# Second convolution: node-row load narrowed to two of the three T1 parts, node input moved from the Vector to the Scalar engine, convolution arena repacked

A Trainium2 kernel in raw Bass, reviewed for correctness before it was run.

## The reference

~~~python
import numpy as np
import jax
import jax.numpy as jnp
def _softmax(x, axis=-1):
    return jax.nn.softmax(x, axis=axis)
def _gelu(x):
    return jax.nn.gelu(x, approximate=True)
def _silu(x):
    return jax.nn.silu(x)
def _sigmoid(x):
    return jax.nn.sigmoid(x)
def _layernorm(x, axis=-1, eps=1e-05):
    m = jnp.mean(x, axis=axis, keepdims=True)
    v = jnp.var(x, axis=axis, keepdims=True)
    return (x - m) / jnp.sqrt(v + eps)
def _scatter_add(tgt, idx, src, axis=0):
    return tgt.at[idx].add(src)
def _segment_sum(src, seg, n):
    return jax.ops.segment_sum(src, seg, n)
kernel_name = 'mk_gnn_preln_d2_gnn_r64_03459a'
def setup_inputs(seed: int=0):
    np.random.seed(seed)
    _w = jnp.asarray
    def _rec_inputs():
        import jax
        import jax.numpy as jnp
        _gk = jax.random.key(seed)
        x = -0.0005121 + 1.001 * jax.random.normal(jax.random.fold_in(_gk, 1), (50000, 64), jnp.float32)
        src = jax.random.randint(jax.random.fold_in(_gk, 2), (25000,), 0, 50000, jnp.int32)
        dst = jax.random.randint(jax.random.fold_in(_gk, 3), (25000,), 0, 50000, jnp.int32)
        _o = jnp.argsort(dst, stable=True)
        src = src[_o]
        dst = dst[_o]
        edge_attr_2 = jax.random.uniform(jax.random.fold_in(_gk, 12), (25000, 2), jnp.float32, 0.0, 1)
        edge_attr_3 = 0.00117183 + 1.0004 * jax.random.normal(jax.random.fold_in(_gk, 13), (25000, 3), jnp.float32)
        return (x, src, dst, edge_attr_2, edge_attr_3)
    x, src, dst, edge_attr_2, edge_attr_3 = _rec_inputs()
    def _L0_gnn_setup():
        import jax, jax.numpy as jnp
        import numpy as np
        K = 5
        def spline_conv(x, edge_index, pseudo, W, root, bias):
            N = x.shape[0]
            src, dst = (edge_index[0], edge_index[1])
            xk = jnp.einsum('ni,kio->nko', x, W)
            v = pseudo * (K - 1)
            bot = jnp.floor(v)
            frac = v - bot
            bot = bot.astype(jnp.int32)
            msg = jnp.zeros((src.shape[0], W.shape[2]), dtype=x.dtype)
            for s0 in (0, 1):
                for s1 in (0, 1):
                    b0 = frac[:, 0] if s0 else 1.0 - frac[:, 0]
                    b1 = frac[:, 1] if s1 else 1.0 - frac[:, 1]
                    basis = b0 * b1
                    idx = jnp.clip(bot[:, 0] + s0, 0, K - 1) + K * jnp.clip(bot[:, 1] + s1, 0, K - 1)
                    msg = msg + basis[:, None] * xk[src, idx]
            agg = jax.ops.segment_max(msg, dst, num_segments=N)
            agg = jnp.where(jnp.isfinite(agg), agg, jnp.zeros_like(agg))
            return agg + x @ root + bias
        key = jax.random.key(seed)
        ks = jax.random.split(key, 8)
        N, E, C = (50000, 25000, 64)
        Cin = C
        s = 1.0 / np.sqrt(25 * Cin)
        return {'x': jax.random.normal(ks[0], (N, C), dtype=jnp.float32), 'edge_index': jax.random.randint(ks[1], (2, E), 0, N, dtype=jnp.int32), 'edge_attr': jax.random.uniform(ks[2], (E, 2), dtype=jnp.float32), 'W1': jax.random.normal(ks[3], (25, C, C), dtype=jnp.float32) * s, 'root1': jax.random.normal(ks[4], (C, C), dtype=jnp.float32) / np.sqrt(C), 'bias1': jnp.zeros((C,), dtype=jnp.float32), 'W2': jax.random.normal(ks[5], (25, C, C), dtype=jnp.float32) * s, 'root2': jax.random.normal(ks[6], (C, C), dtype=jnp.float32) / np.sqrt(C), 'bias2': jnp.zeros((C,), dtype=jnp.float32)}
    _L0_gnn_all = _L0_gnn_setup()
    _L0_gnn_in = {k: v for k, v in _L0_gnn_all.items() if k in ('W1', 'root1', 'bias1', 'W2', 'root2', 'bias2')}
    del _L0_gnn_all
    def _L1_gnn_setup():
        import jax, jax.numpy as jnp
        import numpy as np
        M = 50000
        E = 12500
        C_IN = 64
        C_OUT = 64
        DIM = 3
        RADIUS = 1.0
        EPS = 1e-05
        def layer_norm(x, g, b):
            mu = jnp.mean(x, axis=-1, keepdims=True)
            var = jnp.mean((x - mu) ** 2, axis=-1, keepdims=True)
            return (x - mu) * jax.lax.rsqrt(var + EPS) * g + b
        key = jax.random.key(seed)
        ks = jax.random.split(key, 12)
        inv = 1.0 / np.sqrt(C_OUT)
        return {'source': jax.random.randint(ks[0], (E,), 0, M), 'target': jax.random.randint(ks[1], (E,), 0, M), 'features': jax.random.normal(ks[2], (M, C_IN), dtype=jnp.float32), 'hood_coords': jax.random.normal(ks[3], (E, DIM), dtype=jnp.float32), 'Wd1': jax.random.normal(ks[4], (DIM, C_OUT), dtype=jnp.float32) / np.sqrt(DIM), 'bd1': jnp.zeros((C_OUT,), jnp.float32), 'g1': jnp.ones((C_OUT,), jnp.float32), 'b1': jnp.zeros((C_OUT,), jnp.float32), 'Wd2': jax.random.normal(ks[5], (C_OUT, C_OUT), dtype=jnp.float32) * inv, 'bd2': jnp.zeros((C_OUT,), jnp.float32), 'g2': jnp.ones((C_OUT,), jnp.float32), 'b2': jnp.zeros((C_OUT,), jnp.float32), 'W1': jax.random.normal(ks[6], (C_IN, C_OUT), dtype=jnp.float32) / np.sqrt(C_IN), 'W2': jax.random.normal(ks[7], (C_IN, C_OUT), dtype=jnp.float32) / np.sqrt(C_IN), 'W3': jax.random.normal(ks[8], (C_IN, C_OUT), dtype=jnp.float32) / np.sqrt(C_IN)}
    _L1_gnn_all = _L1_gnn_setup()
    _L1_gnn_in = {k: v for k, v in _L1_gnn_all.items() if k in ('Wd1', 'bd1', 'g1', 'b1', 'Wd2', 'bd2', 'g2', 'b2', 'W1', 'W2', 'W3')}
    del _L1_gnn_all
    return {'x': x, 'src': src, 'dst': dst, 'edge_attr_2': edge_attr_2, 'edge_attr_3': edge_attr_3, 'L0_gnn_W1': _L0_gnn_in['W1'], 'L0_gnn_root1': _L0_gnn_in['root1'], 'L0_gnn_bias1': _L0_gnn_in['bias1'], 'L0_gnn_W2': _L0_gnn_in['W2'], 'L0_gnn_root2': _L0_gnn_in['root2'], 'L0_gnn_bias2': _L0_gnn_in['bias2'], 'L1_gnn_Wd1': _L1_gnn_in['Wd1'], 'L1_gnn_bd1': _L1_gnn_in['bd1'], 'L1_gnn_g1': _L1_gnn_in['g1'], 'L1_gnn_b1': _L1_gnn_in['b1'], 'L1_gnn_Wd2': _L1_gnn_in['Wd2'], 'L1_gnn_bd2': _L1_gnn_in['bd2'], 'L1_gnn_g2': _L1_gnn_in['g2'], 'L1_gnn_b2': _L1_gnn_in['b2'], 'L1_gnn_W1': _L1_gnn_in['W1'], 'L1_gnn_W2': _L1_gnn_in['W2'], 'L1_gnn_W3': _L1_gnn_in['W3']}
def reference(x, src, dst, edge_attr_2, edge_attr_3, L0_gnn_W1, L0_gnn_root1, L0_gnn_bias1, L0_gnn_W2, L0_gnn_root2, L0_gnn_bias2, L1_gnn_Wd1, L1_gnn_bd1, L1_gnn_g1, L1_gnn_b1, L1_gnn_Wd2, L1_gnn_bd2, L1_gnn_g2, L1_gnn_b2, L1_gnn_W1, L1_gnn_W2, L1_gnn_W3):
    import jax
    import jax.numpy as jnp
    def _L0_gnn_ref(x, edge_index, edge_attr, W1, root1, bias1, W2, root2, bias2):
        import jax, jax.numpy as jnp
        import numpy as np
        K = 5
        def spline_conv(x, edge_index, pseudo, W, root, bias):
            N = x.shape[0]
            src, dst = (edge_index[0], edge_index[1])
            xk = jnp.einsum('ni,kio->nko', x, W)
            v = pseudo * (K - 1)
            bot = jnp.floor(v)
            frac = v - bot
            bot = bot.astype(jnp.int32)
            msg = jnp.zeros((src.shape[0], W.shape[2]), dtype=x.dtype)
            for s0 in (0, 1):
                for s1 in (0, 1):
                    b0 = frac[:, 0] if s0 else 1.0 - frac[:, 0]
                    b1 = frac[:, 1] if s1 else 1.0 - frac[:, 1]
                    basis = b0 * b1
                    idx = jnp.clip(bot[:, 0] + s0, 0, K - 1) + K * jnp.clip(bot[:, 1] + s1, 0, K - 1)
                    msg = msg + basis[:, None] * xk[src, idx]
            agg = jax.ops.segment_max(msg, dst, num_segments=N)
            agg = jnp.where(jnp.isfinite(agg), agg, jnp.zeros_like(agg))
            return agg + x @ root + bias
        h = jax.nn.relu(spline_conv(x, edge_index, edge_attr, W1, root1, bias1))
        out = spline_conv(h, edge_index, edge_attr, W2, root2, bias2)
        return out
    def _L1_gnn_ref(source, target, features, hood_coords, Wd1, bd1, g1, b1, Wd2, bd2, g2, b2, W1, W2, W3):
        import jax, jax.numpy as jnp
        import numpy as np
        M = 50000
        E = 12500
        C_IN = 64
        C_OUT = 64
        DIM = 3
        RADIUS = 1.0
        EPS = 1e-05
        def layer_norm(x, g, b):
            mu = jnp.mean(x, axis=-1, keepdims=True)
            var = jnp.mean((x - mu) ** 2, axis=-1, keepdims=True)
            return (x - mu) * jax.lax.rsqrt(var + EPS) * g + b
        m = features.shape[0]
        x = hood_coords / RADIUS
        d = jax.nn.gelu(layer_norm(x @ Wd1 + bd1, g1, b1), approximate=False)
        d = jax.nn.gelu(layer_norm(d @ Wd2 + bd2, g2, b2), approximate=False)
        w1 = features @ W1
        w2 = features @ W2
        w3 = features @ W3
        logits = w1[target] - w2[source] + d
        seg_max = jax.ops.segment_max(logits, target, num_segments=m)
        seg_max = jnp.where(jnp.isfinite(seg_max), seg_max, 0.0)
        e = jnp.exp(logits - seg_max[target])
        denom = jax.ops.segment_sum(e, target, num_segments=m)
        a = e / denom[target]
        out = jax.ops.segment_sum(a * (w3[source] + d), target, num_segments=m)
        return out
    edge_index = jnp.stack([src, dst])
    h = jnp.maximum(_layernorm(x, axis=-1), 0.0)
    x = x + _L0_gnn_ref(h, edge_index, edge_attr_2, L0_gnn_W1, L0_gnn_root1, L0_gnn_bias1, L0_gnn_W2, L0_gnn_root2, L0_gnn_bias2)
    h = jnp.maximum(_layernorm(x, axis=-1), 0.0)
    x = x + _L1_gnn_ref(src, dst, h, edge_attr_3, L1_gnn_Wd1, L1_gnn_bd1, L1_gnn_g1, L1_gnn_b1, L1_gnn_Wd2, L1_gnn_bd2, L1_gnn_g2, L1_gnn_b2, L1_gnn_W1, L1_gnn_W2, L1_gnn_W3)
    return x
_drawn_inputs = setup_inputs
def setup_inputs(seed=0):
    import zlib
    import numpy as np
    out = dict(_drawn_inputs(seed))
    spreads = {'L0_gnn_bias1': (0.0, 0.1),
     'L0_gnn_bias2': (0.0, 0.1),
     'L1_gnn_bd1': (0.0, 0.1),
     'L1_gnn_g1': (1.0, 0.2),
     'L1_gnn_b1': (0.0, 0.1),
     'L1_gnn_bd2': (0.0, 0.1),
     'L1_gnn_g2': (1.0, 0.2),
     'L1_gnn_b2': (0.0, 0.1)}
    factors = {}
    for name, (base, spread) in spreads.items():
        noise = np.random.default_rng([zlib.crc32(name.encode()), seed]).standard_normal(out[name].shape)
        drawn = base * np.exp(spread * noise) if base else spread * noise
        out[name] = jnp.asarray(drawn.astype(out[name].dtype))
    for name, factor in factors.items():
        out[name] = (out[name] * factor).astype(out[name].dtype)
    return out
~~~

## The kernel before

This version passed the check below.

Parts that the change does not touch are left out, as marked.

~~~python
from contextlib import ExitStack
import concourse.bass as bass
from concourse import mybir
F32 = mybir.dt.float32
BF16 = mybir.dt.bfloat16
I32 = mybir.dt.int32
ALU = mybir.AluOpType
ACT = mybir.ActivationFunctionType
AX = mybir.AxisListType.X
P = 128
C = 64
K = 5
TPG = 4
EG = TPG * P
NPP = 8
NG = P * NPP
KC = 3
KO = K * C
KR = 2 * K - 1
ARENA = 15200
U = 68
ROW = 3 * U
SLOTS = 4
RESTART = -(2.0 ** 127)
SKIP = 1000000.0
EPS = 1e-5
UNROLL = 4
# ... lines 28 to 67 left out
def build(nc, a, out):
    E = a["src"].shape[0]
    N = a["x"].shape[0]
    EGROUPS = -(-E // EG)
    NGROUPS = -(-N // NG)
    assert EGROUPS == NGROUPS and EGROUPS % 2 == 1
    G = EGROUPS
    TILES = G * TPG
    MT = 2 * TPG
    MG = -(-TILES // MT)
    LAYER2 = ((0, MG - 6), (MG - 6, MG))
    TAILP = (N - (NGROUPS - 1) * NG) // NPP
# ... lines 80 to 82 left out
    REST = E % P
    with ExitStack() as ctx:
        def sb(name, shape, dt=F32):
            return ctx.enter_context(nc.sbuf_tensor(name, shape, dt))
        def sem(name):
            return ctx.enter_context(nc.semaphore(name))
# ... lines 89 to 94 left out
        T1 = nc.dram_tensor("T1", (3 * N, U), F32, kind="Internal").ap()
        M2 = nc.dram_tensor("M2", (TILES * P + 1, C), F32, kind="Internal").ap()
        MT2 = nc.dram_tensor("MT2", (C, TILES * P), F32, kind="Internal").ap()
        B2 = nc.dram_tensor("B2", (TILES * P, 2 * C), F32, kind="Internal").ap()
        begins_d = nc.dram_tensor("begins_d", (TILES * P + 2,), BF16, kind="Internal").ap()
        ends_d = nc.dram_tensor("ends_d", (TILES * P,), BF16, kind="Internal").ap()
# ... lines 101 to 127 left out
        DT = sb("DT", [P, MG * MT // 2, P])
# ... lines 129 to 131 left out
        class Arena:
            def __init__(self, start=0):
                self.at = start
            def take(self, shape, dt=F32):
                n = 1
                for d in shape[1:]:
                    n *= d
                words = n // 2 if dt == BF16 else n
                v = arena[0:shape[0], self.at:self.at + words]
                self.at += words
# ... lines 142 to 151 left out
        rows_f = first.take([P, 4, 2 * P])
        rows_r = first.take([P, 2, 2 * P], BF16)
        ends_r = first.take([P, 2 * P])
        begins_r = first.take([P, 2 * P])
        ea2 = first.take([P, 2, P * 2])
        ea3 = first.take([P, 2, P * 3])
        vcol = sb("vcol", [P, 2, TILES])
        knots = sb("knots", [P, K + 1])
        mc = DT.rearrange("p t e -> p (t e)").rearrange("p (t c) -> p t c", c=C)
        mst = sb("mst", [P, 3, MG * MT])
        e3s = [sb(f"e3s{i}", [P, MT * 4]) for i in (0, 1)]
        gath = [sb(f"gath{i}", [P, TPG, 2, ROW]) for i in range(SLOTS)]
        gidx = [sb(f"gidx{i}", [P, 2 * TPG], I32) for i in range(SLOTS)]
        sidx = [sb(f"sidx{i}", [P, TPG], I32) for i in range(SLOTS)]
        srow = [sb(f"srow{i}", [P, TPG, U]) for i in range(SLOTS)]
        lnc = sb("lnc", [P, 2 * TPG, C])
        lnq = sb("lnq", [P, 2 * TPG, C])
        a0r = sb("a0r", [P, TPG, KR])
        jst = sb("jst", [P, 5, TPG + NPP])
        msg = sb("msg", [P, TPG, C])
        nhT = sb("nhT", [P, 4 * P])
        nst = sb("nst", [P, 4, NPP])
        conv_mem = Arena()
        nx = [conv_mem.take([P, NPP, U]) for _ in (0, 1)]
        nt = [conv_mem.take([P, NPP, ROW]) for _ in (0, 1)]
        no = [conv_mem.take([P, NPP, U]) for _ in (0, 1)]
        nln, nq, nh = (conv_mem.take([P, NPP, C]) for _ in range(3))
        mlp_mem = Arena(conv_mem.at)
        V = conv_mem.take([P, TPG, K * C])
        ZT = [conv_mem.take([P, K, P]) for _ in (0, 1)]
        Z = [conv_mem.take([P, TPG // 2, K * P]) for _ in (0, 1)]
        agg = [conv_mem.take([C, EG]) for _ in (0, 1)]
        ehT = conv_mem.take([P, 4 * P])
        be = [conv_mem.take([P, TPG, 2 * C]) for _ in (0, 1)]
        mx = [mlp_mem.take([P, MT * C]) for _ in (0, 1)]
        mg = [mlp_mem.take([P, MT * C]) for _ in (0, 1)]
        mq = [lnc, lnq]
        e3T = [nhT[0:4 * MT, i * P:i * P + P] for i in (0, 1)]
        att_mem = Arena()
        x1 = [att_mem.take([P, 2 * TPG, C]) for _ in range(SLOTS)]
        b2 = [att_mem.take([P, TPG, 2 * C]) for _ in (0, 1)]
        runs = [att_mem.take([C, EG]) for _ in (0, 1)]
        XR, rstd = (att_mem.take([P, EG]) for _ in (0, 1))
        pp = att_mem.take([P, EG])
        full = [att_mem.take([C, EG]) for _ in (0, 1)]
        held = [att_mem.take([P, EG + 1]) for _ in (0, 1)]
        sums = [att_mem.take([P, EG]) for _ in (0, 1)]
        rec = [att_mem.take([P, TPG, C])]
        XT = [att_mem.take([P, EG]) for _ in (0, 1)]
# ... lines 201 to 212 left out
        PREP = 10
        COLS = len(turns)
        ROW_LOADS = 16 * 19
        MLP_WEIGHTS = 16 * (2 + 1 + 2 * len(mcol))
        WEIGHTS = 16 * (2 * (K + 4) + 6)
        bank = [ctx.enter_context(nc.psum_tensor(f"bank{i}", [P, 512], F32)) for i in range(8)]
# ... lines 219 to 296 left out
        def _(sp):
# ... lines 298 to 338 left out
            def step1(g):
                if (g + 2).within(G):
# ... lines 341 to 344 left out
                    sp.sem_inc(sp_gate, 1)
                    rows, p = node_rows(a["x"], n)
                    sp.dma_start(nx[n.parity][0:p, :, 0:C], rows).then_inc(s["nload"][n.parity], 16)
                if (g + 1).within(G):
                    load_ends(s, g + 1)
                    n = g + 1
                    wait_fill(sp, s["nload"], n, 16)
                    sp.sem_inc(sp_gate, 1)
                    rows, p = node_rows(T1n, n)
                    sp.dma_start(rows[:, :, 2 * U:ROW], nx[n.parity][0:p]).then_inc(s["xstore"][n.parity], 16)
                if g.within(G):
                    wait(sp, s["out"], g, "out")
                    sp.sem_inc(sp_gate, 1)
                    rows, p = node_rows(T1n, g)
                    sp.dma_start(rows[:, :, U:2 * U], no[g.parity][0:p]).then_inc(s["nstore"][g.parity], 16)
            each(sp, step1, 2, 0, ahead=3)
            t = cs[2]
            scatter_done(sp, s)
            stores_done(sp, s["nstore"])
            stores_done(sp, s["xstore"])
            def step2(g):
                if (g - 2).within(G):
                    n = g - 2
                    wait(sp, t["row"], n)
                    sp.sem_inc(sp_gate, 1)
                    sp.dma_start(M2[bass.ds(n.from_end(G, EG, 1), EG)].rearrange("(t p) c -> p t c", p=P),
                                 srow[n.slot(SLOTS)][:, :, 0:C]).then_inc(t["mstore"][n.parity], 16)
                if (g - 1).within(G):
                    n = g - 1
                    wait(sp, t["out"], n, "out")
                    sp.sem_inc(sp_gate, 1)
                    rows, p = node_rows(out, n)
                    sp.dma_start(rows, no[n.parity][0:p, :, 0:C]).then_inc(t["nstore"][n.parity], 16)
                if (g + 1).within(G):
                    n = g + 1
                    wait(sp, t["xn"], n - 2)
                    sp.sem_inc(sp_gate, 1)
                    wait(sp, t["out"], n - 2, "acc")
                    sp.sem_inc(sp_gate, 1)
                    rows, p = node_rows(T1n, n)
                    sp.dma_start(nt[n.parity][0:p], rows).then_inc(t["nload"][n.parity], 16)
                if (g - 1).within(G):
                    n = g - 1
                    wait(sp, t["agg"], n)
                    sp.sem_inc(sp_gate, 1)
                    sp.dma_start(MT2[:, bass.ds(n.from_end(G, EG), EG)], agg[n.parity]).then_inc(t["tstore"][n.parity], 16)
                if (g + 1).within(G):
                    load_ends(t, g + 1)
                if g.within(G):
                    wait(sp, t["base"], g, "out")
                    sp.sem_inc(sp_gate, 1)
                    sp.dma_start(B2[bass.ds(g.from_end(G, EG), EG)].rearrange("(t p) c -> p t c", p=P),
                                 be[g.parity]).then_inc(t["bstore"][g.parity], 16)
            each(sp, step2, 1, 2)
            for name in ("mstore", "tstore", "bstore"):
                stores_done(sp, t[name])
            def step3(g):
                if (g + 2).within(G):
                    n = g + 2
                    wait(sp, at["full"], n - 2)
                    sp.sem_inc(sp_gate, 1)
                    sp.dma_start(runs[n.parity][:, :], MT2[:, bass.ds(n.times(EG), EG)]).then_inc(at["rload"][n.parity], 16)
                    wait(sp, at["s1"], n - SLOTS, "max")
                    sp.sem_inc(sp_gate, 1)
                    sp.dma_start(begins_cut[n.slot(SLOTS)][:, :],
                                 begins_d[bass.ds(n.times(EG), EG + 2)].rearrange("(a e) -> a e", a=1).broadcast_to([P, EG + 2]))\
                        .then_inc(at["cut"][n.slot(SLOTS)], 16)
                if (g + 1).within(G):
# ... lines 413 to 419 left out
        def _(pool):
# ... lines 421 to 427 left out
            for i in (0, 1):
                W = a[f"L0_gnn_W{i + 1}"]
# ... lines 430 to 438 left out
                pool.dma_start(bias[i][:, :], a[f"L0_gnn_bias{i + 1}"].rearrange("(a c) -> a c", a=1)
                              .broadcast_to([P, C])).then_inc(s_w, 16)
            for q in (0, 1):
                pool.dma_start(Wqk[0:C, q, :], a["L1_gnn_W1"]).then_inc(s_w, 16)
# ... lines 443 to 510 left out
        def _(act):
# ... lines 512 to 531 left out
            def gidx1(g):
                wait_fill(act, cs[1]["gathered"], g - 2, 16 * TPG)
                act.activation(gidx[g.parity][:, 0:TPG], back_tiles_of(srcI, g), ACT.Copy).then_inc(cs[1]["gidx"].sem, 1)
            def gidx2(g):
                wait_fill(act, cs[2]["gathered"], g - SLOTS, 32 * TPG)
# ... lines 537 to 539 left out
            def hat_weights():
# ... lines 541 to 548 left out
                act.wait_ge(s_hat, 2 * K + 2)
                act.activation(A0[:, :, K:KR], A0[:, :, 0:K - 1], ACT.Copy).then_inc(s_hat, 1)
            ZP = 80
            T1z = T1.rearrange("(p r three) u -> three p r u", p=ZP, three=3)
            act.wait_ge(s_rows, ROW_LOADS)
            act.dma_start(T1z[0], zero[0:ZP, :].unsqueeze(1).broadcast_to([ZP, N // ZP, U])).then_inc(s_zero, 16)
            act.wait_ge(s_col, COLS)
            for g in (0, 1):
                gidx1(Group(None, g))
            def step(g):
                if (g + 2).within(MG):
                    e = g + 2
                    wait(act, m1["turn"], e - 2)
                    act.activation(e3s[e.parity][:, :].rearrange("p (t c) -> p t c", c=4),
                                   E3x[:, bass.ds(e.times(MT), MT), :], ACT.Copy).then_inc(m1["copy"].sem, 1)
                if (g + 1).within(MG):
                    e = g + 1
                    wait(act, m1["turn"], e)
                    wait(act, m1["product"], e - 2)
                    act.activation(e3T[e.parity], bank[e.parity][0:4 * MT, 0:P], ACT.Copy)\
                        .then_inc(m1["turned"].sem, 1)
                if g.h is None and g.off == 0:
# ... lines 571 to 594 left out
            layer2(*LAYER2[0])
            def conv(n):
                s = cs[n]
                def step(g):
                    def evacuate(g, j):
                        wait(act, s["turn"], g, f"t{j}")
                        first, chunks = (0, 2) if j % 2 == 0 else (2, 3)
                        act.activation(ZT[j // 2][:, first:first + chunks, :], bank[j % 2][:, 0:chunks * P], ACT.Relu)\
                            .then_inc(s["zt"].sem, 1)
                    if n == 1 and (g + 3).within(G, 2):
                        gidx1(g + 3)
                    if n == 2 and (g + 3).within(G, SLOTS):
                        gidx2(g + 3)
                    if n == 1 and (g - 1).within(G):
                        e = g - 1
                        wait_fill(act, s["scattered"], e - SLOTS, 16 * TPG)
                        act.activation(sidx[e.slot(SLOTS)][:, :], back_tiles_of(thirdI, e), ACT.Copy)\
                            .then_inc(s["sidx"].sem, 1)
                        act.activation(srow[e.slot(SLOTS)][:, :, C], back_tiles_of(rowI, e), ACT.Copy)\
                            .then_inc(s["rowid"].sem, 1)
                    if n == 2 and g.within(G):
                        wait(act, s["et"], g)
                        wait(act, s["er"], g - 1)
                        act.activation(ehT[:, :], bank[6][:, :], ACT.Relu).then_inc(s["ets"].sem, 1)
                    if g.within(G):
                        evacuate(g, 2)
                    if n == 2 and g.within(G):
                        wait_fill(act, s["gathered"], g, 32 * TPG)
                        act.activation(back_tiles_of(idxI, g), gath[g.slot(SLOTS)][:, :, 0, C], ACT.Copy)\
                            .then_inc(s["idx"].sem, 1)
                    if n == 1 and (g + 2).within(G):
                        wait(act, s["ecen"], g + 2)
                        wait(act, s["evar"], g + 1)
                        act.activation(lnq[:, 0:TPG, :], lnc[:, half_of(g), :], ACT.Square)\
                            .then_inc(s["esq"].sem, 1)
                    if n == 1 and (g + 1).within(G):
                        wait(act, s["ncen"], g + 1)
                        wait(act, s["nvar"], g)
                        act.activation(nq[:, :, :], nln[:, :, :], ACT.Square).then_inc(s["nsq"].sem, 1)
                    if n == 1 and g.within(G):
                        wait(act, s["npe"], g, "nt")
                        act.activation(nhT[:, :], bank[6][:, :], ACT.Relu).then_inc(s["nts"].sem, 1)
                    if g.within(G):
                        evacuate(g, 3)
                    if n == 2 and g.within(G):
                        wait(act, s["npe"], g, "nt")
                        act.activation(nhT[:, :], bank[6][:, :], ACT.Relu).then_inc(s["nts"].sem, 1)
                    if n == 1 and ((g + 1).within(G) or (g + 2).within(G)):
                        wait(act, s["norm"], g + 2, "eps")
                        act.activation(jst[:, 4, :], jst[:, 2, :], ACT.Sqrt).then_inc(s["root"].sem, 1)
                    if (g + 1).within(G):
                        evacuate(g + 1, 0)
                        evacuate(g + 1, 1)
                    if (g - 1).within(G):
# ... lines 649 to 652 left out
                        act.activation(srow[e.slot(SLOTS)][:, :, 0:C],
                                       bank[5][:, 0:TPG * C].rearrange("p (t c) -> p t c", c=C), ACT.Copy)\
                            .then_inc(s["row"].sem, 1)
                each(act, step, 3, 1, ahead=3)
# ... lines 657 to 667 left out
            def copy_gidx(g):
                wait_fill(act, at["gathered"], g - SLOTS, 16 * TPG)
                act.activation(gidx[g.slot(SLOTS)][:, 0:TPG], tiles_of(idxI, g), ACT.Copy).then_inc(at["gidx"].sem, 1)
            for i in range(SLOTS):
                wait_fill(act, cs[2]["gathered"], Group(None, G - SLOTS + i), 32 * TPG)
# ... lines 673 to 684 left out
            def step(g):
                if (g - 1).within(G):
                    e = g - 1
                    wait_fill(act, at["scattered"], e - SLOTS, 16 * TPG)
                    act.activation(sidx[e.slot(SLOTS)][:, :], tiles_of(outI, e), ACT.Copy).then_inc(at["sidx"].sem, 1)
                if (g - 1).within(G):
                    e = g - 1
# ... lines 692 to 697 left out
                if (g + 1).within(G):
                    e = g + 1
                    wait(act, at["xt"], e)
                    wait(act, at["ce"], e - 1)
                    act.activation(XR[:, :], bank[0][:, :], ACT.Copy).then_inc(at["xr"].sem, 1)
                if (g + 3).within(G, SLOTS):
                    copy_gidx(g + 3)
# ... lines 705 to 719 left out
                if (g + 1).within(G):
                    e = g + 1
                    wait(act, at["var"], e)
                    wait(act, at["xts"], e - 1)
                    act.activation(rstd[:, :], bank[7][:, :], ACT.Ln, bias=eps_col[:, :]).then_inc(at["rstd"].sem, 1)
                    wait(act, at["rstd"], e, "ln")
                    act.activation(rstd[:, :], rstd[:, :], ACT.Exp, scale=-0.5).then_inc(at["rstd"].sem, 1)
            each(act, step, 3, 1, ahead=3)
        @block.tensor
        def _(pe):
# ... lines 730 to 752 left out
            def turn_chunk(g, s, mx):
                wait(pe, s["norm"], g)
                wait(pe, s["gelu"], g - 2)
                for q in range(MT // 2):
# ... lines 757 to 773 left out
            def conv(n):
# ... lines 775 to 786 left out
                def product_pair(g, q):
                    def part(r, chunk, weights, rows, start, stop):
                        return pe.matmul(bank[2 + r][:, 0:KO], ZT[q][rows, chunk, :],
                                         Wk[n - 1][rows, weights].rearrange("p k o -> p (k o)"), start=start, stop=stop)
                    whole, low, high = slice(0, P), slice(0, C), slice(C, P)
                    wait(pe, s["zt"], g, f"zt{2 * q}")
                    wait(pe, s["comb"], g - 1 if q == 0 else g, "v2" if q == 0 else "v0")
                    part(0, 0, 0, whole, True, False)
                    part(0, 1, 1, whole, False, False)
                    wait(pe, s["zt"], g, f"zt{2 * q + 1}")
                    wait(pe, s["comb"], g - 1 if q == 0 else g, "v3" if q == 0 else "v1")
                    part(0, 2, 2, low, False, True).then_inc(s["prod"].sem, 1)
                    part(1, 2, 2, high, True, False)
# ... lines 800 to 808 left out
                def turn_nodes(g):
                    wait(pe, s["xn"], g)
                    if n == 1:
                        wait(pe, s["nts"], g - 1)
# ... lines 813 to 815 left out
                    for q in range(4):
                        tr = pe.transpose(bank[6][:, q * P:q * P + P],
                                          nh[:, 2 * q:2 * q + 2, :].rearrange("p t c -> p (t c)"), ident[:, :])
                    tr.then_inc(s["npe"].sem, 1)
                def node_roots(g):
                    wait(pe, s["nts"], g)
# ... lines 822 to 825 left out
                    for q in range(4):
                        mm = pe.matmul(bank[7][:, q * P:q * P + P], nhT[:, q * P:q * P + P], root[n - 1][:, :],
                                       start=True, stop=True)
                    mm.then_inc(s["npe"].sem, 1)
                def turn_ends(g):
                    wait(pe, s["h"], g)
# ... lines 832 to 890 left out
            def step(g):
# ... lines 892 to 897 left out
                if (g + 1).within(G):
# ... lines 899 to 910 left out
                    wait(pe, at["sq"], e)
                    wait(pe, at["rstd"], e - 1, "ln")
                    pe.sem_inc(pe_gate, 1)
                    pe.matmul(bank[7][:, :], means[:, :], squares, start=True, stop=True).then_inc(at["var"].sem, 1)
# ... lines 915 to 933 left out
        def _(dve):
            V_ = nc.vector
# ... lines 936 to 981 left out
            def centre_weights(n, w, p, b):
# ... lines 983 to 986 left out
                dve.wait_ge(s_wc, 3 * n + 1)
                V_.tensor_scalar(mean, total, -1.0 / C, None, ALU.mult).then_inc(s_wc, 1)
                dve.wait_ge(s_wc, 3 * n + 2)
                V_.tensor_tensor(w[:, :, :], w[:, :, :], mean.unsqueeze(2).broadcast_to([p, b, C]), ALU.add)\
# ... lines 991 to 1000 left out
            def roots(s, n):
                end_of(dve, s["var"], MG)
                V_.tensor_scalar(mst[:, 1, :], mst[:, 0, :], 1.0 / C, EPS, ALU.mult, ALU.add).then_inc(s_mvar, 1)
                dve.wait_ge(s_mroot, n)
                V_.reciprocal(mst[:, 1, :], mst[:, 2, :]).then_inc(s_mem, 1)
                dve.wait_ge(s_mem, 9 + n)
            def norm(g, s, mx):
                wait(dve, s["turn"], g - 2)
                V_.tensor_tensor(as_chunk(mx[g.parity]), chunk_of(mc, g),
                                 mst[:, 1, bass.ds(g.times(MT), MT)].unsqueeze(2).broadcast_to([P, MT, C]),
                                 ALU.mult).then_inc(s["norm"].sem, 1)
            def set_up():
                dve.wait_ge(s_mw, MLP_WEIGHTS)
# ... lines 1014 to 1046 left out
            def layer2(first, last):
                def step(g):
                    if (g + 2).within(last, first):
                        norm(g + 2, m2, mx)
                    if g.within(last, first):
                        wait(dve, m2["product"], g)
                        V_.tensor_tensor(chunk_of(mc, g), as_chunk(bank[2 + g.parity][:, :]),
                                         bd2[:, :, :].broadcast_to([P, MT, C]), ALU.add).then_inc(m2["keep"].sem, 1)
                    if (g - 1).within(last, first):
                        var(g - 1, m2)
                each(dve, step, 2, 1, last, first=first)
            layer2(*LAYER2[0])
            def conv(n):
                s = cs[n]
                jsum, jmean, jv, jy, jt = (jst[:, k, :] for k in range(5))
                def scaled(g):
                    wait(dve, s["norm"], g, "rstd")
                    wait(dve, s["z"], g - 1, "z3")
                    V_.tensor_tensor(a0r[:, :, :], back_tiles_of(A0, g),
                                     jy[:, 0:TPG].unsqueeze(2).broadcast_to([P, TPG, KR]), ALU.mult)\
                        .then_inc(s["a0r"].sem, 1)
                def sum_ends(g):
# ... lines 1069 to 1071 left out
                    rows = gath[g.slot(SLOTS)].rearrange("p t e c -> p (t e) c")
                    V_.tensor_tensor((lnc, lnq)[g.parity][:, :, :], rows[:, :, 0:C], rows[:, :, U:U + C], ALU.add)\
                        .then_inc(s["h"].sem, 1)
                def spread_z(g, j):
                    knots_of = slice(0, K) if j % 2 == 0 else slice(K - 1, KR)
                    if n == 1:
                        wait(dve, s["a0r"], g)
                        w = a0r[:, j, knots_of]
                    else:
                        wait(dve, s["h"], g)
                        w = A0[:, bass.ds(g.from_end(G, TPG, j), 1), knots_of].rearrange("p t k -> p (t k)")
                    wait(dve, s["turn"], g - 2, f"t{j}")
                    if n == 1:
                        i = g.parity * TPG + j
                        row = lnc[:, i:i + 1, :]
                    else:
                        row = (lnc, lnq)[g.parity][:, 2 * j:2 * j + 1, :]
                    at_ = j % 2 * KO
                    V_.tensor_tensor(Z[g.parity][:, j // 2, at_:at_ + KO].rearrange("p (k c) -> p k c", c=C),
                                     row.broadcast_to([P, K, C]),
                                     w.unsqueeze(2).broadcast_to([P, K, C]), ALU.mult).then_inc(s["z"].sem, 1)
                def scan(g):
                    wait(dve, s["mt"], g)
# ... lines 1095 to 1099 left out
                    V_.tensor_tensor_scan(agg[g.parity][:, ::-1], ends_cut[g.parity][:, ::-1],
                                          bank[4][0:C, ::-1], agg[1 - g.parity][:, 0:1], ALU.add, ALU.max)\
                        .then_inc(s["agg"].sem, 1)
                def weigh(g, j):
                    wait(dve, s["prod"], g, f"m{j}")
                    wait(dve, s["comb"], g - 1, "msg")
                    V_.tensor_tensor(V[:, j].rearrange("p (k o) -> p k o", o=C),
                                     bank[2 + j % 2][:, 0:KO].rearrange("p (k o) -> p k o", o=C),
                                     A1[:, bass.ds(g.from_end(G, TPG, j), 1), :].rearrange("p t k -> p (t k)")
                                     .unsqueeze(2).broadcast_to([P, K, C]), ALU.mult).then_inc(s["comb"].sem, 1)
                def add_pairs(g):
                    wait(dve, s["comb"], g, "v3")
                    V_.tensor_tensor(V[:, :, 0:2 * C], V[:, :, 0:2 * C], V[:, :, 2 * C:4 * C], ALU.add)\
                        .then_inc(s["comb"].sem, 1)
                def add_quads(g):
                    wait(dve, s["comb"], g, "pair")
                    V_.tensor_tensor(V[:, :, 0:C], V[:, :, 0:C], V[:, :, C:2 * C], ALU.add)\
                        .then_inc(s["comb"].sem, 1)
                def add_last(g):
                    wait(dve, s["comb"], g, "quad")
                    wait(dve, s["mt"], g - 1)
                    V_.tensor_tensor(msg[:, :, :], V[:, :, 0:C], V[:, :, 4 * C:5 * C], ALU.add)\
                        .then_inc(s["comb"].sem, 1)
                def node_in(g):
                    if n == 1:
                        wait(dve, s["norm"], g + 1, "rstd")
                        wait(dve, s["npe"], g - 1, "nt")
                        V_.tensor_tensor(nh[:, :, :], nln[:, :, :],
                                         jy[:, TPG:].unsqueeze(2).broadcast_to([P, NPP, C]), ALU.mult)\
                            .then_inc(s["xn"].sem, 1)
                    else:
                        wait_fill(dve, s["nload"], g, 16)
                        wait(dve, s["npe"], g - 1, "nt")
                        V_.tensor_tensor(nh[:, :, :], nt[g.parity][:, :, 0:C], nt[g.parity][:, :, U:U + C], ALU.add)\
                            .then_inc(s["xn"].sem, 1)
                def node_out(g):
                    wait(dve, s["npe"], g, "nr")
                    wait_fill(dve, s["nstore"], g - 2, 16)
                    r = bank[7][:, :].rearrange("p (t c) -> p t c", c=C)
                    o = no[g.parity][:, :, 0:C]
                    if n == 2:
                        V_.tensor_tensor(o, r, nt[g.parity][:, :, 2 * U:2 * U + C], ALU.add).then_inc(s["out"].sem, 1)
                        wait(dve, s["out"], g, "acc")
                        r = o
                    V_.tensor_tensor(o, r, bias[n - 1][:, :].unsqueeze(1).broadcast_to([P, NPP, C]), ALU.add)\
                        .then_inc(s["out"].sem, 1)
                def base_out(g):
                    wait(dve, s["er"], g)
                    wait_fill(dve, s["bstore"], g - 2, 16)
                    r = bank[7][:, :].rearrange("p (t c) -> p t c", c=C)
                    o = be[g.parity].rearrange("p t (e c) -> p (t e) c", c=C)
                    rows = gath[g.slot(SLOTS)].rearrange("p t e c -> p (t e) c")
                    V_.tensor_tensor(o, r, rows[:, :, 2 * U:2 * U + C], ALU.add).then_inc(s["base"].sem, 1)
                    wait(dve, s["base"], g, "acc")
                    V_.tensor_tensor(o, o, bias[1][:, :].unsqueeze(1).broadcast_to([P, NPP, C]), ALU.add)\
                        .then_inc(s["base"].sem, 1)
                def sums(g):
                    wait(dve, s["norm"], g - 1, "eps")
                    if g.within(G):
                        wait_fill(dve, s["gathered"], g, 16 * TPG)
                        V_.tensor_reduce(jsum[:, 0:TPG], gath[g.parity][:, :, 0, 0:C], AX, ALU.add)\
                            .then_inc(s["esum"].sem, 1)
                    if (g - 1).within(G):
                        wait_fill(dve, s["nload"], g - 1, 16)
                        V_.tensor_reduce(jsum[:, TPG:], nx[1 - g.parity][:, :, 0:C], AX, ALU.add)\
                            .then_inc(s["nsum"].sem, 1)
                def mean(g):
# ... lines 1167 to 1171 left out
                    wait(dve, s["ncen"], g - 2)
                    V_.tensor_scalar(jmean, jsum, -1.0 / C, None, ALU.mult).then_inc(s["norm"].sem, 1)
                def centre_rows(g):
                    wait(dve, s["norm"], g, "mean")
                    if g.within(G):
                        wait(dve, s["z"], g - 2, "z3")
                        V_.tensor_tensor(lnc[:, half_of(g), :], gath[g.parity][:, :, 0, 0:C],
                                         jmean[:, 0:TPG].unsqueeze(2).broadcast_to([P, TPG, C]), ALU.add)\
                            .then_inc(s["ecen"].sem, 1)
                    if (g - 1).within(G):
                        wait(dve, s["xn"], g - 2)
                        V_.tensor_tensor(nln[:, :, :], nx[1 - g.parity][:, :, 0:C],
                                         jmean[:, TPG:].unsqueeze(2).broadcast_to([P, NPP, C]), ALU.add)\
                            .then_inc(s["ncen"].sem, 1)
                def variances(g):
# ... lines 1187 to 1192 left out
                def plus_eps(g):
                    if g.within(G):
                        wait(dve, s["evar"], g)
                    if (g - 1).within(G):
                        wait(dve, s["nvar"], g - 1)
                    V_.tensor_scalar(jv, jsum, 1.0 / C, EPS, ALU.mult, ALU.add).then_inc(s["norm"].sem, 1)
                def step(g):
                    now, ahead = g.within(G), (g + 1).within(G)
                    e = g + 2
                    stats = n == 1 and (e.within(G) or ahead)
                    def roots():
                        if stats:
                            wait(dve, s["root"], e)
                            V_.reciprocal(jy, jt).then_inc(s["norm"].sem, 1)
                    if now and n == 1:
                        node_in(g)
                    if ahead and n == 1:
                        scaled(g + 1)
                    if now:
                        weigh(g, 0)
                    if ahead and n == 2:
                        sum_ends(g + 1)
                    if stats:
                        sums(e)
                    if ahead:
                        spread_z(g + 1, 0)
                    if stats:
                        mean(e)
                    if ahead:
                        spread_z(g + 1, 1)
                    if stats:
                        centre_rows(e)
                    if now:
                        weigh(g, 1)
                        if n == 2:
                            node_in(g)
                    if (g - 1).within(G):
                        scan(g - 1)
                    if now and n == 2:
                        base_out(g)
                    if stats:
                        variances(e)
                    if ahead:
                        spread_z(g + 1, 2)
                    if stats:
                        plus_eps(e)
                    if now:
                        weigh(g, 2)
                    if ahead:
                        spread_z(g + 1, 3)
                    if now:
                        weigh(g, 3)
                    roots()
                    if now:
                        add_pairs(g)
                        add_quads(g)
                        add_last(g)
                        node_out(g)
                each(dve, step, 2, 1)
            dve.wait_ge(s_w, WEIGHTS)
# ... lines 1253 to 1258 left out
            roots(m2, 2)
            each(dve, lambda g: norm(g, m3, mx3), 0, 0, MG)
            V_.memset(held[1][:, EG:EG + 1], RESTART).then_inc(s_mem, 1)
            V_.memset(full[1][:, EG - 1:EG], 0.0).then_inc(s_mem, 1)
# ... lines 1263 to 1272 left out
            def x1_ends(g):
                wait_fill(dve, at["gathered"], g, 16 * TPG)
                wait_fill(dve, at["bload"], g, 16)
                X = x1[g.slot(SLOTS)].rearrange("p (t e) c -> p t e c", e=2)
# ... lines 1277 to 1282 left out
            def normalise(g):
                wait(dve, at["rstd"], g, "exp")
                wait(dve, at["q"], g - 2, "q2")
                V_.scalar_tensor_tensor(out=XT[g.parity][:, :], in0=bank[0][:, :], scalar=0.0, in1=rstd[:, :],
                                        op0=ALU.max, op1=ALU.mult).then_inc(at["xts"].sem, 1)
            def next_cut(g):
                return begins_cut[g.slot(SLOTS)][:, 1:EG + 1]
# ... lines 1290 to 1301 left out
            def weigh_values(g):
                wait(dve, at["exp"], g, "p")
                wait(dve, at["q"], g, "q2")
                V_.tensor_tensor(pp[C:P, :], pp[C:P, :], bank[4 + g.parity][C:P, :], ALU.mult).then_inc(s2.sem, 1)
            def running_sums(g):
                wait(dve, s2, g, "pv")
                wait(dve, at["exp"], g, "d0")
                wait(dve, at["rt"], g - 2)
                V_.tensor_tensor_scan(sums[g.parity][:, :], bank[2 + g.parity][:, :], pp[:, :], sums[1 - g.parity][:, EG - 1:EG],
                                      ALU.mult, ALU.add).then_inc(s2.sem, 1)
            def finish(g):
                wait(dve, at["rec"], g, "exp")
                r = rec[g.parity]
                V_.tensor_tensor(r[:, :, :], r[:, :, :], output[:, :, 1, :], ALU.mult).then_inc(fin.sem, 1)
                wait(dve, fin, g, "y")
                wait_fill(dve, at["scattered"], g - SLOTS, 16 * TPG)
# ... lines 1318 to 1337 left out
_INS = ["x", "src", "dst", "edge_attr_2", "edge_attr_3", "L0_gnn_W1", "L0_gnn_root1", "L0_gnn_bias1", "L0_gnn_W2",
        "L0_gnn_root2", "L0_gnn_bias2", "L1_gnn_Wd1", "L1_gnn_bd1", "L1_gnn_g1", "L1_gnn_b1", "L1_gnn_Wd2",
        "L1_gnn_bd2", "L1_gnn_g2", "L1_gnn_b2", "L1_gnn_W1", "L1_gnn_W2", "L1_gnn_W3"]
def kernel(**inputs):
# ... lines 1342 to 1347 left out
    for name in _INS:
        v = _np.ascontiguousarray(inputs[name])
        arrays[f"in_{name}_dram"] = v
        args[name] = nc.dram_tensor(f"in_{name}_dram", v.shape, _mybir.dt.from_np(v.dtype), kind="ExternalInput").ap()
    shape = arrays["in_x_dram"].shape
    out = nc.dram_tensor("out_0_dram", shape, _mybir.dt.float32, kind="ExternalOutput").ap()
# ... lines 1354 to 1357 left out
~~~

## The change

Nodes that receive an edge get their final row from the attention scatter, so the dense node pass of the second convolution only matters for nodes with no incoming edge, whose first-layer aggregate is zero. The pass therefore needs only the root part and the saved x of each `T1` row. `nt` shrinks from `ROW` to `2 * U` columns and its load moves a third less data. The addition on the busy Vector engine becomes a plain Scalar-engine copy into `nh`, which raises the same `xn` count, and the arena saves 1088 words per partition.

~~~diff
--- before.py
+++ after.py
@@ -172,9 +172,9 @@
         nhT = sb("nhT", [P, 4 * P])
         nst = sb("nst", [P, 4, NPP])
         conv_mem = Arena()
         nx = [conv_mem.take([P, NPP, U]) for _ in (0, 1)]
-        nt = [conv_mem.take([P, NPP, ROW]) for _ in (0, 1)]
+        nt = [conv_mem.take([P, NPP, 2 * U]) for _ in (0, 1)]
         no = [conv_mem.take([P, NPP, U]) for _ in (0, 1)]
         nln, nq, nh = (conv_mem.take([P, NPP, C]) for _ in range(3))
         mlp_mem = Arena(conv_mem.at)
         V = conv_mem.take([P, TPG, K * C])
@@ -381,9 +381,9 @@
                     sp.sem_inc(sp_gate, 1)
                     wait(sp, t["out"], n - 2, "acc")
                     sp.sem_inc(sp_gate, 1)
                     rows, p = node_rows(T1n, n)
-                    sp.dma_start(nt[n.parity][0:p], rows).then_inc(t["nload"][n.parity], 16)
+                    sp.dma_start(nt[n.parity][0:p], rows[:, :, U:ROW]).then_inc(t["nload"][n.parity], 16)
                 if (g - 1).within(G):
                     n = g - 1
                     wait(sp, t["agg"], n)
                     sp.sem_inc(sp_gate, 1)
@@ -615,8 +615,11 @@
                     if n == 2 and g.within(G):
                         wait(act, s["et"], g)
                         wait(act, s["er"], g - 1)
                         act.activation(ehT[:, :], bank[6][:, :], ACT.Relu).then_inc(s["ets"].sem, 1)
+                        wait_fill(act, s["nload"], g, 16)
+                        wait(act, s["npe"], g - 1, "nt")
+                        act.activation(nh[:, :, :], nt[g.parity][:, :, 0:C], ACT.Copy).then_inc(s["xn"].sem, 1)
                     if g.within(G):
                         evacuate(g, 2)
                     if n == 2 and g.within(G):
                         wait_fill(act, s["gathered"], g, 32 * TPG)
@@ -1120,26 +1123,20 @@
                     wait(dve, s["mt"], g - 1)
                     V_.tensor_tensor(msg[:, :, :], V[:, :, 0:C], V[:, :, 4 * C:5 * C], ALU.add)\
                         .then_inc(s["comb"].sem, 1)
                 def node_in(g):
-                    if n == 1:
-                        wait(dve, s["norm"], g + 1, "rstd")
-                        wait(dve, s["npe"], g - 1, "nt")
-                        V_.tensor_tensor(nh[:, :, :], nln[:, :, :],
-                                         jy[:, TPG:].unsqueeze(2).broadcast_to([P, NPP, C]), ALU.mult)\
-                            .then_inc(s["xn"].sem, 1)
-                    else:
-                        wait_fill(dve, s["nload"], g, 16)
-                        wait(dve, s["npe"], g - 1, "nt")
-                        V_.tensor_tensor(nh[:, :, :], nt[g.parity][:, :, 0:C], nt[g.parity][:, :, U:U + C], ALU.add)\
-                            .then_inc(s["xn"].sem, 1)
+                    wait(dve, s["norm"], g + 1, "rstd")
+                    wait(dve, s["npe"], g - 1, "nt")
+                    V_.tensor_tensor(nh[:, :, :], nln[:, :, :],
+                                     jy[:, TPG:].unsqueeze(2).broadcast_to([P, NPP, C]), ALU.mult)\
+                        .then_inc(s["xn"].sem, 1)
                 def node_out(g):
                     wait(dve, s["npe"], g, "nr")
                     wait_fill(dve, s["nstore"], g - 2, 16)
                     r = bank[7][:, :].rearrange("p (t c) -> p t c", c=C)
                     o = no[g.parity][:, :, 0:C]
                     if n == 2:
-                        V_.tensor_tensor(o, r, nt[g.parity][:, :, 2 * U:2 * U + C], ALU.add).then_inc(s["out"].sem, 1)
+                        V_.tensor_tensor(o, r, nt[g.parity][:, :, U:U + C], ALU.add).then_inc(s["out"].sem, 1)
                         wait(dve, s["out"], g, "acc")
                         r = o
                     V_.tensor_tensor(o, r, bias[n - 1][:, :].unsqueeze(1).broadcast_to([P, NPP, C]), ALU.add)\
                         .then_inc(s["out"].sem, 1)
@@ -1223,10 +1220,8 @@
                     if stats:
                         centre_rows(e)
                     if now:
                         weigh(g, 1)
-                        if n == 2:
-                            node_in(g)
                     if (g - 1).within(G):
                         scan(g - 1)
                     if now and n == 2:
                         base_out(g)
~~~

## The check

The check is the build for the chip, then a run in the instruction-level simulator with its race detector on. The run must end, and the outputs must be finite and agree with the reference within bounds. The ways it can end:

A. it passes
B. a data race: two accesses to the same memory (SBUF, PSUM or DRAM) that nothing orders, a PSUM bank conflict among them
C. a semaphore race: a wait that different increments can meet, or an increment or clear that is not ordered with a wait and can change what the wait sees
D. deadlock or hang: instructions wait on each other for ever, whether the build finds the cycle, the simulator stops, or the run times out
E. NaN or inf turns up in an output or on the way
F. wrong values: finite, but they differ from the reference by more than the check allows
G. a read of memory that was never written or still holds another tile's data, or an access out of bounds
H. the build refuses the kernel: no space, an operand or instruction that the hardware rules do not allow, or a check of the builder such as low-precision accumulation
I. the chip stops the program with an error

## The review, before the run

**Numerics.** Dropping part 0 looks like a lost aggregate. However, the old `node_out` for `n == 2` already left out the layer-2 aggregate. Destination nodes are rebuilt through `B2`, `MT2`, `M2` and the final scatter. A node with no incoming edge has zero in part 0, so its `h` is relu of part 1 alone. The new indices agree: `rows[:, :, U:ROW]` puts part 1 at `0:C` and x at `U:U + C`. This holds provided the hidden scatter overwrites rather than accumulates, which the old code already implies.

**`nh`.** ACT writes it and PE transposes it. Reuse is held by `wait(act, s["npe"], g - 1, "nt")`. At g = 0 that wait is empty, but ACT waited for conv 1's last "nt" before its own `nhT` evacuation. Safe.

**`nt`.** The load fills it, ACT reads part 1 and DVE reads x. DVE no longer waits on `nload` itself. The order runs nload → ACT → `xn` → PE → `npe` "nr" → DVE. A reload waits for `xn` and `out` "acc" of n-2. Safe.

**Counts and deadlock.** `xn` still rises once per group, 49 times in conv 2, now from ACT. `nload(g)` is issued in SP step g-1 after `out(g-2)`, and needs only ACT and DVE steps up to g-2. No cycle found.

**Shapes.** The copy is [128, 8, 64] on both sides in fp32. The 106-partition tail leaves old but written data in `nt[0]`, as before.

**Arena.** `nt` shrinks, so everything after it in `conv_mem` moves down 1088 words, while `att_mem` still starts at 0.

| buffer | before | after |
|---|---|---|
| `nx` | 0–1088 | 0–1088 |
| `nt` | 1088–4352 | 1088–3264 |
| `no[0]` | 4352–4896 | 3264–3808 |
| `no[1]` | 4896–5440 | 3808–4352 |
| `nh` | 6464–6976 | 5376–5888 |

In attention, `x1` is 0–2048, `b2` 2048–3072, `runs[0]` 3072–3584, `runs[1]` 3584–4096 and `XR` 4096–4608.

Before the change, `runs` lay wholly inside `nt[1]`. Its readers had finished once SP passed `wait(sp, t["out"], n, "out")`. Now `runs[0]` covers words 3264–3584 of `no[0]`, and `runs[1]` covers the rest of `no[0]` plus 3808–4096 of `no[1]`. The overlap is on partitions 0–63.

`no` is the source of the DMA `sp.dma_start(rows, no[n.parity][0:p, :, 0:C]).then_inc(t["nstore"][n.parity], 16)`. DVE waits on `nstore` only for g-2, so when conv 2 ends the stores of groups 47 (`no[1]`) and 48 (`no[0]`) may be outstanding.

After `each(sp, step2, 1, 2)`, SP drains only `("mstore", "tstore", "bstore")`. The first trips of `step3` then write `runs[0]` and `runs[1]`. Their only guard, `wait(sp, at["full"], n - 2)`, is empty for n = 0 and 1. No shown wait on SP's path is on `t["nstore"]` for 47 or 48. The later M2 and MT2 stores carry other semaphores.

Issue on one queue does not replace the wait: the Trainium skill's page "DMA: Bandwidth & Descriptors" makes the completion semaphore the ordering an author has. The M2 store's round trip makes a wrong value unlikely in practice, but a detector looking for an ordering edge may find none. The race closes if the detector counts same-queue DMAs as ordered.

**Other moved aliases.** The memset of `held[1][:, EG:EG + 1]`, word 7681, moves from `V` to `ZT[0]`. DVE has waited for the last `prod`, so PE has finished reading it. `XR` also touched `no` in the old layout, so an ordering to ACT exists in hidden code, but nothing shown carries it to SP's first loads. Aliases with the `first` arena and with buffers taken in lines 201–212 cannot be seen.

**Least trusted place:** the first two `runs` loads over the last two `no` stores.

A 0.27, B 0.63, C 0.02, D 0.02, E 0.01, F 0.02, G 0.02, H 0.01, I 0.00

Forecast: B.

## The result

The version failed with a data race.

~~~text
RaceCondition: Single-core race (core 0)
WRITE(arena) without proper synchronization with prior op READ(arena) that updates c2_tstore_even to 400, but this WRITE only waited on c2_tstore_even >= 384. The prior op is SDMA packets on HWDGE queue of SP (qSPDynamicHW) engines 0,1,2,3,4,5,6,7,8,9,10,11,12,13,14,15 (#507 on engine 0).
Prior Instruction I-710 :  SP DMACopy out=[dt.float32@MT2_set:[[25088, 64], [1, 512]]] in=[dt.float32@arena_set+11008:[[15200, 64], [1, 512]]] queue=qSPDynamicHW mode=Copy oob_is_err=True cce_op=AluOpType.bypass single_packet=False ant_dge_precooked=False  update:S[c2_tstore_even]+=16
Current Instruction I-8289 : DVE TensorTensor out=[dt.float32@arena_set+10498:[[15200, 128], [1, 512]]] in=[dt.float32@DT_set+512:[[12800, 128], [1, 512]], dt.float32@mst_set+208:[[600, 128], [1, 8], [0, 64]]] op=AluOpType.mult  update:S[mlp3_norm]++1
~~~

## The repair

A later version passed the same check. Against the failing version:

~~~diff
--- before.py
+++ after.py
@@ -167,19 +167,19 @@
         lnc = sb("lnc", [P, 2 * TPG, C])
         lnq = sb("lnq", [P, 2 * TPG, C])
         a0r = sb("a0r", [P, TPG, KR])
         jst = sb("jst", [P, 5, TPG + NPP])
         msg = sb("msg", [P, TPG, C])
         nhT = sb("nhT", [P, 4 * P])
         nst = sb("nst", [P, 4, NPP])
         conv_mem = Arena()
         nx = [conv_mem.take([P, NPP, U]) for _ in (0, 1)]
-        nt = [conv_mem.take([P, NPP, 2 * U]) for _ in (0, 1)]
+        nt = [conv_mem.take([P, NPP * ROW])[:, 0:NPP * 2 * U].rearrange("p (t u) -> p t u", u=2 * U) for _ in (0, 1)]
         no = [conv_mem.take([P, NPP, U]) for _ in (0, 1)]
         nln, nq, nh = (conv_mem.take([P, NPP, C]) for _ in range(3))
         mlp_mem = Arena(conv_mem.at)
         V = conv_mem.take([P, TPG, K * C])
         ZT = [conv_mem.take([P, K, P]) for _ in (0, 1)]
         Z = [conv_mem.take([P, TPG // 2, K * P]) for _ in (0, 1)]
         agg = [conv_mem.take([C, EG]) for _ in (0, 1)]
         ehT = conv_mem.take([P, 4 * P])
         be = [conv_mem.take([P, TPG, 2 * C]) for _ in (0, 1)]
~~~

## Why

**The fault.** Taking `nt` as `[P, NPP, 2 * U]` saves 544 words per buffer, 1088 in all. Every later buffer of `conv_mem` therefore moves down 1088 words, while `att_mem = Arena()` still starts at word 0 of the same `arena`. The two layouts share memory across phases, so the shift changes which attention-phase buffer lies over which convolution buffer.

Summing the takes:

| buffer | before | failing version |
|---|---|---|
| `V` | 6976–8256 | 5888–7168 |
| `ZT` | 8256–9536 | 7168–8448 |
| `Z` | 9536–12096 | 8448–11008 |
| `agg[0]` | 12096–12608 | 11008–11520 |

The prior instruction reads 64 partitions of 512 words at `arena_set+11008`. That is `agg[0]`, the source of the `MT2` store.

On the other side, the shown `att_mem` takes end with `XT` at word 9986. One more 512-word buffer ends at 10498, where the message puts the write. The write's inputs are `DT_set+512` and `mst_set+208`. `mst` has 200 words per row, so 208 is row 1, chunk 1. The instruction is therefore `norm` at g = 1, writing `mx3[1]` over words 10498–11010. The definition of `mx3` lies in left-out lines, but the address fits a take after `XT`.

The overlap is words 11008 and 11009 on partitions 0–63: the last two words of `mx3[1]` and the first two columns of `agg[0]`.

**The missing order.** G is 49, so even groups 0 to 48 make 25 stores and `c2_tstore_even` ends at 25 × 16 = 400. The last one, group 48, is the reported prior operation. DVE had waited only for 384, which is 24 stores, through group 46. That is the count needed to reuse `agg[0]` for the scan of group 48.

SP does wait for the rest, in `for name in ("mstore", "tstore", "bstore"):`, but by itself that orders SP, not DVE. DVE goes on to `each(dve, lambda g: norm(g, m3, mx3), 0, 0, MG)`. The only wait in `norm` is `wait(dve, s["turn"], g - 2)`, which is empty at g = 1. Some lines between are left out, but the message shows that nothing there carried the 400 to DVE.

Before the change, words 10498–11010 lay inside `Z`, which PE reads, and that version passed.

**The repair.** It changes one line. `conv_mem.take([P, NPP * ROW])` reserves the old 1632 words per buffer, and the slice with its `rearrange` gives the same `[P, NPP, 2 * U]` view. All offsets return to their old values, `agg[0]` goes back to 12096, and the reported pair no longer shares a byte. That is a real cure for this pair, not a silenced check.

It adds no wait, so the arena still depends on its offsets for correctness. It also gives back the 1088 saved words. The narrower load, the ACT copy into `nh` and the new `node_out` index all remain in the passing version, so none of them is enough to cause the failure.

An alternative would keep the compact layout and make DVE wait for the final `tstore` counts before the `m3` norms (not run). It might not be enough by itself.

**Not settled.** The report names one race. Whether other pairs also raced, among them the `runs` loads over the `no` stores, is not shown. The repair restores those offsets as well.

## On a chip

It could do harm: if the Vector engine wrote words 11008–11009 before the last `MT2` store had read them, the first two columns of `MT2` would receive values of the edge MLP in place of the layer-2 running maximum. This rests on the code and on the skill's DMA page, which names the completion semaphore as the order an author has; how often the store would lose on a chip is not run.

## The review in hindsight

The letter was right, and so was the class of cause: the 1088-word shift put an attention buffer over the source of a conv-2 store that might still be in flight. The pair was not the reported one. The review named the `runs` loads over the `no` stores, and no run confirms or refutes that.

The miss starts with a table that stops at `nh`. The other store sources, `agg` and `be`, were never placed, although the shown sizes put `agg[0]` at 11008. The step "After `each(sp, step2, 1, 2)`, SP drains only `("mstore", "tstore", "bstore")`" was right for SP, but the review did not go on to ask whether DVE had waited for the final `tstore`. By itself that drain covers SP alone.

The shown DVE code enters `norm(g, m3, mx3)` with a wait that is empty on its first two trips, so that wait would not guard any buffer it writes over `agg`. The address of `mx3` was in left-out lines, probably 201–212, which the review flagged as unseen, so the exact overlap could only be suspected.

## What to carry to other kernels

When a buffer in a bump-allocated arena changes size, recompute every later offset and compare it with each other phase that starts again at word 0 of the same memory. For each new overlap, take the last users of the old buffer, the DMA stores first, and check that the engine making the new write has waited for the final count, itself or through a semaphore raised after such a wait. A drain on the queue engine does not by itself order another engine, and reuse waits like those shown here, inside a double-buffered loop, leave the last store of each buffer uncovered.
